# A change to a kernel

A Trainium2 kernel in raw Bass. Each change is traced through the code before it is run; then its result is given, and at the end why.

## The inputs

The reference program's inputs, by name, type and shape:

~~~text
x: float32 [625, 768]
src: int32 [10000]
dst: int32 [10000]
edge_type_34: int32 [10000]
edge_type_8: int32 [10000]
L0_gnn_W1: float32 [8, 768, 768]
L0_gnn_root1: float32 [768, 768]
L0_gnn_b1: float32 [768]
L0_gnn_W2: float32 [8, 768, 768]
L0_gnn_root2: float32 [768, 768]
L0_gnn_b2: float32 [768]
L1_gnn_W_rel: float32 [34, 768, 768]
L1_gnn_W_root: float32 [768, 768]
L1_gnn_b_rgcn: float32 [768]
L1_gnn_W_gcn: float32 [768, 768]
L1_gnn_b_gcn: float32 [768]
L2_gnn_W1: float32 [768, 768]
L2_gnn_a_src1: float32 [8, 96]
L2_gnn_a_dst1: float32 [8, 96]
L2_gnn_b1: float32 [768]
L2_gnn_W2: float32 [768, 768]
L2_gnn_a_src2: float32 [1, 768]
L2_gnn_a_dst2: float32 [1, 768]
L2_gnn_b2: float32 [768]
L3_gnn_W: float32 [64, 64]
L3_gnn_attn_l: float32 [1, 12, 64]
L3_gnn_attn_r: float32 [1, 12, 64]
L3_gnn_W_res: float32 [64, 64]
~~~

## The kernel

This version passes the check below. Parts that the changes do not touch are left out, as marked.

~~~python
from contextlib import ExitStack
import concourse.bass as bass
from concourse import mybir
ALU = mybir.AluOpType
ACT = mybir.ActivationFunctionType
AX = mybir.AxisListType
F32 = mybir.dt.float32
F32R = mybir.dt.float32r
F16 = mybir.dt.float16
I32 = mybir.dt.int32
P = 128
N, D, E = 625, 768, 10000
NG = -(-N // P)
NP = NG * P
LAST = N - (NG - 1) * P
KT = D // P
HALF = D // 2
# ... lines 18 to 21 left out
H2, C2 = 8, 96
# ... lines 23 to 30 left out
GB = 6
# ... lines 32 to 38 left out
CW = NP // 2
EPS = 1e-5
ds = bass.ds
def gnn_kernel(nc, a, out):
    ctx = ExitStack()
    with ctx:
# ... lines 45 to 49 left out
        hT_hi = sb("hT_hi", [P, KT, NP], F32R)
        hT_lo = sb("hT_lo", [P, KT, NP], F32R)
# ... lines 52 to 61 left out
        with nc.sbuf_tensor("arena_head", [P, 1280], F32):
            with nc.sbuf_tensor("mrow", [P, 2, NP], F32R) as mrow:
# ... lines 64 to 66 left out
        arena = sb("arena", [P, 6528 + GB * D])
        cg_hi, cg_lo = (arena_r[:, 4608 + NG * NP * i:4608 + NG * NP * (i + 1)].rearrange("p (g n) -> p g n", g=NG) for i in range(2))
        raw = arena[:, 0:4608].rearrange("p (b k n) -> p b k n", b=2, k=KT)
        ust = arena[:, 4608:6528].rearrange("p (g n) -> p g n", g=NG)
        gat = arena[:, 6528:6528 + GB * D].rearrange("p (b n) -> p b n", b=GB)
        ring = arena[:, 6528 - (RB - GB) * D:6528 + GB * D].rearrange("p (b n) -> p b n", b=RB)
        rowS = arena[:, 0:1280].rearrange("p (b n) -> p b n", b=2)
        zt = arena[:, 2560:5760].rearrange("p (b n) -> p b n", b=NG)
# ... lines 75 to 80 stand in the diff
                pass
        with nc.sbuf_tensor("onehot_r", [P, MB, P], F32R) as onehot_r:
            pass
        onehot = sb("onehot", [P, MB, P])
        late_hi, late_lo = (t[:].rearrange("p k n -> p (k n)")[:, 0:MB * D].rearrange("p (b n) -> p b n", b=MB)
                            for t in (hT_hi, hT_lo))
        def parts_of(ph):
            return (late_hi, late_lo) if ph == 2 else (msg[:, 0], msg[:, 1])
        cl_hi, cl_lo = (t[:].rearrange("p j k n -> p (j k n)")[:, 0:NG * NP].rearrange("p (g n) -> p g n", g=NG) for t in (w_hi, w_lo))
        counts = sb("counts", [P, 2, NG, NP])
# ... lines 91 to 97 left out
        vec = sb("vec", [P, 2, D])
# ... lines 99 to 103 left out
        has, rank, key, urow = (ctw[:, NP * i:NP * (i + 1)] for i in range(4))
        ov_f = ctw[0:1, NP * 4:NP * 4 + 4 * TO * R1].rearrange("p (a b) -> p a b", a=4)
        ov_cmp = gat[0:1].rearrange("p b n -> p (b n)").bitcast(F16)[:, 0:NV * TO * R1].rearrange("p (a b) -> p a b", a=NV)
        hasT = counts[:, 1].rearrange("p g n -> p (g n)")[:, NP * 4 + 4 * TO * R1:NP * 4 + 4 * TO * R1 + NG * R1]
        src_rows = h[:, 0:2 * TC, :]
        hc = [[t[:].rearrange("p k n -> p (k n)")[:, KT * TC * P * i:KT * TC * P * (i + 1)].rearrange("p (k n) -> p k n", k=KT)
               for t in (hT_hi, hT_lo)] for i in range(2)]
        hv_hi, hv_lo = (t[:].rearrange("p k n -> p (k n)")[:, 0:KT * P].rearrange("p (k n) -> p k n", k=KT)
                        for t in (hT_hi, hT_lo))
# ... lines 113 to 173 left out
        ident = sb("ident", [P, P])
        iota = sb("iota", [P, P + 2])
        iota16 = sb("iota16", [P, NP + 1], F16)
# ... lines 177 to 184 left out
        al_all = sb("al", [P, NG * 4 * H3])
# ... lines 186 to 190 left out
        bd = arena[:, 8832:9088].rearrange("p (k n) -> p k n", k=2)
        bd_hi = sb("bd_hi", [P, 2, P], F32R)
        bd_lo = sb("bd_lo", [P, 2, P], F32R)
        sc_f = arena[:, 9600:9600 + SCW]
        bd_sum = arena[:, 9856:9856 + P]
        sc_p = arena[:, 10000:10000 + D]
        w64 = arena[0:64, 9088:9344].rearrange("p (k n) -> p k n", k=2)
        ps = ctx.enter_context(nc.psum_tensor("ps", [P, 8, 512], F32))
        psf = ps[:].rearrange("p b n -> p (b n)")
        U = nc.dram_tensor("U", [R1 * NP, D], F32, kind="Internal").ap()
        UMAIN = R1 * TO * P
        urow_d = nc.dram_tensor("urow_d", [R1 * NP, 1], F32, kind="Internal").ap()
        h_d = nc.dram_tensor("h_d", [NP, D], F32, kind="Internal").ap()
        kinv_d = nc.dram_tensor("kinv_d", [NP, R0 + R1], F32, kind="Internal").ap()
        rows_d = nc.dram_tensor("rows_d", [3, 2 * H3, NP], F32, kind="Internal").ap()
        S = {n: sem(n) for n in (
            "x_dma edges_in nop w64_in consts vec_ok ln_var ln_std ln_h hT_tp hT_hi hT_lo "
            "w_hi w_first w_lo steps evac pool_idx msg_oh msg_hi msg_lo agg_pe acc_out "
            "srt_rs srt_ps srt_rhs srt_mm srt_tab cnt_oh cnt_pe k_inv kinv_st w_pr w_done "
            "key_ok key_tp ov_ok urow_st urow_ok u_zero l_oh l_pe l_ix h_st hc_tp hc_hi hc_lo "
            "v_in v_hi v_lo v_mm v_ev "
            "c_oh c_pe ct_tp ct_cp ct_lo deg_ok deg_sq gcn_y gcn_mm gcn_ev x_ok ln_c ln_cc ct_ln cl_hi "
            "elu_v elu_m elu_e bd_tp bd_ok ft_mm ft_ev chain").split()}
        w_in = [sem("w_in0"), sem("w_in1")]
        v_in = [sem("v_in0"), sem("v_in1")]
        u_st = [sem(f"u_st{g}") for g in range(NG)]
        hc_in = [sem("hc_in0"), sem("hc_in1")]
        vw_in = [[sem(f"vw_in{k}{j}") for j in range(2)] for k in range(2)]
        v_st = [sem(f"v_st{j}") for j in range(2)]
# ... lines 220 to 226 stand in the diff
        Q_C1, Q_C2 = 0, 2 * (R0 + 1)
        Q_L1 = 2 * Q_C2
        Q_GCN = Q_L1 + 2 * (R1 + 1)
        Q_G1, Q_G2 = Q_GCN + 2, Q_GCN + 4
        Q_END = Q_G2 + 2
        Q_REL = Q_L1 + 2
        S_REL = NG * Q_REL
        S_SKIP = 2 * R1 * (NG - TC)
        Q_SPLIT = {Q_G1: Q_G2, Q_G2: Q_END}
        ST_C1, ST_C2, ST_L1 = 0, 2 * R0, 4 * R0
        def terms(b):
            return ps[:, 4 * b:4 * b + 2, 0:NP // 2]
# ... lines 239 to 250 left out
        assert ZN * ZR >= UMAIN - R0 * NP
# ... lines 252 to 259 left out
        def sums(c0, g=None):
            if g is None:
                return ps[:, 0:NG, :] if c0 == 0 else psf[:, 512 * NG:512 * NG + 256 * NG].rearrange("p (g n) -> p g n", g=NG)
            return psf[:, ds(512 * g, 512)] if c0 == 0 else psf[:, ds(512 * NG + 256 * g, 256)]
        @block.sync
        def _(sp):
# ... lines 266 to 276 left out
            def store(it, o, r, hf):
                for g in range(NG):
                    sp.wait_ge(S["evac"], 5 * (o + 2 * it) + g + 3)
                    sp.dma_start(U[ds(r * NP + g * P, P), hf * HALF:(hf + 1) * HALF], ust[:, g, :]).then_inc(u_st[g], 16)
            def phase(Wr, root, o, nr, after):
# ... lines 282 to 296 left out
                if o == Q_C2:
# ... lines 298 to 300 left out
                    sp.dma_start(urow_d.rearrange("(r n) o -> r (n o)", n=NP), urow).then_inc(S["urow_st"], 16)
# ... lines 302 to 309 left out
            def vector(name, v):
                if v >= 2:
                    sp.wait_ge(S["vec_ok"], v - 1)
# ... lines 313 to 317 left out
                sp.dma_start(vec[:, v % 2, :], src.partition_broadcast(P)).then_inc(v_in[v % 2], 16)
# ... lines 319 to 338 left out
            def store_rel(it, j):
                for g in range(TC):
                    sp.wait_ge(S["evac"], S_REL + 2 * TC * it + TC * j + g + 3)
# ... lines 342 to 362 left out
            each_further(sp, n_ov, further_w)
            sp.wait_ge(S["w_lo"], Q_REL + 2 * R1 + 2)
            sp.wait_ge(S["v_lo"], n_ov * 2 + 2)
            for k in range(2):
                load(0, Q_GCN + k, halves(a["L1_gnn_W_gcn"], k))
            vector("L1_gnn_b_gcn", 3)
            for k in range(2):
# ... lines 370 to 387 stand in the diff
                        spread(rows_d[n, ds(2 * it + j + 2, 1), :], j, rowS, s[f"rs{j}"])
                    for j in range(2):
                        sp.wait_ge(s["z_ok"], 5 * (2 * it + j) + 5)
                        spread(rows_d[n, ds(2 * it + j + 2 + H, 1), :], j, rowD, s[f"rd{j}"])
                if H > 1:
                    with sp.Fori(0, H // 2 - 1) as it:
                        pair(it)
# ... lines 395 to 416 left out
        def _(pool):
            pool.memset(x[:, NG - 1, :], 0.0).then_inc(S["consts"], 1)
            pool.memset(ident[:], 0.0).then_inc(S["consts"], 1)
# ... lines 420 to 426 left out
            pool.affine_select(out=ident[:], in_=ident[:], compare_op=ALU.not_equal, fill=1.0, base=0,
# ... lines 428 to 434 left out
            pool.iota(iota16[:], [[1, NP + 1]], base=0, channel_multiplier=0, allow_small_or_imprecise_dtypes=True).then_inc(S["consts"], 1)
            pool.iota(iota128[:], [[P, EC]], base=0, channel_multiplier=0, allow_small_or_imprecise_dtypes=True).then_inc(S["consts"], 1)
            def indices(table, it, j, k):
                pool.tensor_copy(ixb[:, j:j + GB], ix[:, table, ds(GU * it + j, GB)]).then_inc(S["pool_idx"], 1)
                pool.wait_ge(S["pool_idx"], NT // GB * k + 2 * it + j // GB + 1)
                pool.sem_inc(S["nop"], 1)
# ... lines 441 to 471 left out
            for b in range(R1 // 2):
# ... lines 473 to 478 left out
                if b == 0:
                    pool.wait_ge(S["l_ix"], 2)
                    pool.indirect_dma_start(out=h[:, 2 * TC, :], out_offset=None, in_=h_d,
                                            in_offset=bass.IndirectOffsetOnAxis(ap=vidx[:], axis=0)).then_inc(S["v_in"], 16)
# ... lines 483 to 493 left out
            def further_rows(c, k, q):
                with pool.If(c + 1 < n_ov):
                    pool.wait_ge(S["l_ix"], c + 3)
                    pool.sem_inc(S["nop"], 1)
                    pool.indirect_dma_start(out=h[:, 2 * TC, :], out_offset=None, in_=h_d,
                                            in_offset=bass.IndirectOffsetOnAxis(ap=vidx[:], axis=0)).then_inc(S["v_in"], 16)
# ... lines 500 to 503 left out
            for j in range(2):
                pool.wait_ge(v_st[j], n_ov * 16 + 16)
                pool.sem_inc(S["nop"], 1)
            gathers(2)
        @block.scalar
        def _(act):
            cp, rl = ACT.Copy, ACT.Relu
            def split(it, o):
                act.wait_ge(w_in[o % 2], 16 * (it + o // 2 + 1))
                act.wait_ge(S["steps"], 5 * (o + 2 * it) + 5)
                act.activation(w_hi[:, o % 2], raw[:, o % 2], cp).then_inc(S["w_hi"], 1)
            def evac(it, o, g, dst, stored):
# ... lines 516 to 519 left out
                act.activation(dst, ps[:, (o + g) % 2, 0:HALF] if len(dst.shape) == 2 else
                               ps[:, (o + g) % 2, 0:HALF].rearrange("p (h c) -> p h c", h=dst.shape[1]), cp).then_inc(S["evac"], 1)
# ... lines 522 to 524 left out
            def transpose(k, fn):
                for kt in range(KT):
                    act.wait_ge(S["hT_tp"], KT * k + kt + 1)
                    b = 2 * (kt % TB)
                    act.activation(hT_hi[:, kt, :], psf[:, 512 * b:512 * b + NP], fn).then_inc(S["hT_hi"], 1)
# ... lines 530 to 545 left out
            def further_hi(k, q, j):
                act.wait_ge(vw_in[k][j], 16 * q + 16)
                act.activation(w_hi[:, j], raw_v[k][:, j], cp).then_inc(S["v_hi"], 1)
# ... lines 549 to 553 left out
            def relations(o, st):
# ... lines 555 to 560 left out
                def pair(it, last):
                    for rr in range(2):
                        for j in range(2):
                            end = last and rr == 1
                            if not (end and j == 1):
                                act.wait_ge(w_in[1 - j], 16 * (2 * it + rr + j + Q_REL // 2 + 1))
                                act.wait_ge(S["steps"], S_REL + 4 * TC * it + TC * (2 * rr + j) + 10)
                                act.activation(w_hi[:, 1 - j, 0:KT // 2], raw[:, 1 - j, 0:KT // 2], cp).then_inc(S["w_first"], 1)
                                act.activation(w_hi[:, 1 - j, KT // 2:KT], raw[:, 1 - j, KT // 2:KT], cp).then_inc(S["w_hi"], 1)
# ... lines 570 to 573 left out
                            for g in range(TC):
# ... lines 575 to 577 left out
                                act.activation(ust[:, TC * j + g, :], ps[:, g, 0:HALF], cp).then_inc(S["evac"], 1)
                                if last and k < NG:
                                    act.wait_ge(S["ct_tp"], k + 1)
                                    act.activation(CT[:, k, :], psf[:, 2048:2048 + NP], cp).then_inc(S["ct_cp"], 1)
# ... lines 582 to 587 left out
                act.wait_ge(S["evac"], S_REL + 2 * TC * R1 + 2)
# ... lines 589 to 592 left out
                act.sem_inc(S["evac"], S_SKIP)
            def further():
# ... lines 595 to 598 left out
                def tile(c, m, q):
                    r = act.value_load(ov[0:1, 0, ds(c, 1)], min_val=0, max_val=R1 - 1)
                    k = act.value_load(ov[0:1, 1, ds(c, 1)], min_val=0, max_val=TO - 1)
                    for j in range(2):
                        act.wait_ge(S["v_mm"], 2 * c + j + 1)
                        act.wait_ge(v_st[j], 16 * c + 16)
                        act.activation(ust[:, j, :], ps[:, 4 + j, 0:HALF], cp).then_inc(S["v_ev"], 1)
# ... lines 606 to 615 left out
                split(0, Q_GCN)
                act.wait_ge(S["deg_ok"], 1)
                act.activation(std[:], deg[:], ACT.Sqrt).then_inc(S["deg_sq"], 1)
            def messages(ph, t0=0, t1=NT):
                for t in range(t0, t1):
                    if t % TW == TW - 1:
# ... lines 622 to 624 left out
                        act.activation(parts_of(ph)[0][:, t // TW % MB, :], ring[:, n % RB, :], cp,
                                       scale=wgt[:, ph // 2, t:t + 1]).then_inc(S["msg_hi"], 1)
            def messages_root(ph, q):
                messages(ph, 0, ROOT_T)
                split(0, q)
                messages(ph, ROOT_T)
                act.wait_ge(S["evac"], 5 * (q - 2) + 2)
                act.sem_inc(S["evac"], 2 * NG)
            act.wait_ge(S["consts"], 15)
            act.sem_inc(S["evac"], 2)
            for j in range(2):
                act.sem_inc(v_st[j], 16)
            ln(0)
            split(0, 0)
# ... lines 639 to 650 left out
            transpose(3, cp)
            def counts_hi(s):
                act.wait_ge(S["deg_ok"], 2)
                act.activation(cg_hi[:, s, :], CT[:, s, :], cp).then_inc(S["ct_cp"], 1)
            def gcn_hi(k, g):
                act.wait_ge(S["steps"], 5 * (Q_GCN + k) + g + 11)
                act.activation(rg_hi[:, g, k * HALF:(k + 1) * HALF], ps[:, (Q_GCN + k + g) % 2, 0:HALF], cp,
                               scale=dinv[:, g:g + 1]).then_inc(S["gcn_y"], 1)
            split(0, Q_GCN + 1)
            for k in range(2):
                for g in range(NG):
                    if k == 0:
# ... lines 663 to 673 stand in the diff
            act.wait_ge(S["ln_c"], 1)
            act.activation(CT, CT, ACT.Ln).then_inc(S["ln_cc"], 1)
            dense(Q_G1, lambda g, k: R[:, g, 0:H2 * (C2 + 1)].rearrange("p (h c) -> p h c", c=C2 + 1)[:, 4 * k:4 * k + 4, 0:C2])
            def logs(n, ts=range(NG)):
                for t in ts:
                    act.activation(cl_hi[:, t, :], CT[:, t, :], cp).then_inc(S["cl_hi"], 1)
            def rows(n):
                H, s = HEADS[n][0], A[n]
                act.wait_ge(s["row_tp"], 1)
                act.activation(alT[0:2 * H, :], psf[0:2 * H, 1024:1024 + NP], cp).then_inc(s["row_cp"], 1)
            def head_rows(n, it, j, part):
                s = A[n]
                hd = 2 * it + j
                act.wait_ge(s["row_tp"], 2 * hd + part + 2 + (n == 2))
                c = slice(512 * part, min(512 * (part + 1), NP))
                act.activation(mrow[0:2, j, c], ps[0:2, 7, 0:c.stop - c.start], cp).then_inc(s["row_cp"], 1)
            def tiles_(n, out_tile):
                H, s = HEADS[n][0], A[n]
                def z(it, i):
# ... lines 693 to 696 left out
                    act.activation(zt[:, t, :], rowD[:, j % 2, :], rl,
                                   bias=AL[n][:, t, 3, ds(2 * it + j, 1)], scale=0.8).then_inc(s["z_ok"], 1)
                def e(it, i):
                    act.wait_ge(s["l_ok"], 10 * it + i + 1)
                    if H > 1:
                        act.wait_ge(s["o_mm"], 10 * it + i + 1)
                    act.activation(out_tile(i % 2, i % NG), zt[:, i % NG, :], ACT.Exp,
                                   bias=AL[n][:, i % NG, 2, ds(2 * it + i // NG, 1)]).then_inc(s["p_ok"], 1)
                def heads(it, m, last):
                    for i in range(m):
# ... lines 707 to 712 left out
                        if H > 1 and i == 2 and not first:
# ... lines 714 to 718 left out
                if H == 1:
                    heads(0, NG, True)
                else:
                    heads(0, 2 * NG, False)
                    with act.Fori(1, H // 2 - 1) as it:
                        heads(it, 2 * NG, False)
# ... lines 725 to 734 stand in the diff
                c = slice(k * HALF, (k + 1) * HALF)
                act.activation(R[:, :, c], R[:, :, c], ACT.Exp).then_inc(S["elu_e"], 1)
            split(0, Q_G2)
            transpose(5, cp)
            dense(Q_G2, lambda g, k: R[:, g, k * HALF:(k + 1) * HALF])
            def spread(row, bank, done, k):
                act.wait_ge(A[1]["row_st"], k)
                act.activation(row[:, 0, :].rearrange("p (b n) -> p b n", b=2), ps[:, bank:bank + 2, 0:CW], cp).then_inc(done, 16)
            logs(1, range(3))
            rows(1)
# ... lines 745 to 750 left out
            tiles_(1, lambda b, t: h[:, t, 0:NP])
            ln(3)
            transpose(6, rl)
            act.wait_ge(A[2]["row_tp"], 1)
            act.activation(alT[0:2 * H3, 0:CW], ps[0:2 * H3, 3, 0:CW], cp)
            act.activation(alT[0:2 * H3, CW:NP], ps[0:2 * H3, 7, 0:CW], cp).then_inc(A[2]["row_cp"], 1)
            for g in range(NG):
                act.wait_ge(S["ft_mm"], g + 1)
                src = psf[:, 512 * FT_BANK[g % 2]:512 * (FT_BANK[g % 2] + 3)].rearrange("p (t k n) -> p t k n", t=KT, k=2)
                act.activation(R[:, g, :].rearrange("p (t h c) -> p t h c", t=KT, c=C3 + 1)[:, :, :, 0:C3],
                               src[:, :, 0, :].rearrange("p t (h c) -> p t h c", c=C3), cp).then_inc(S["ft_ev"], 1)
                act.activation(h[:, g, :].rearrange("p (t n) -> p t n", t=KT), src[:, :, 1, :], cp).then_inc(S["ft_ev"], 1)
# ... lines 763 to 767 left out
        def _(dve):
            n_chain = [0]
            def link(ins):
                n_chain[0] += 1
                ins.then_inc(S["chain"], 1)
                dve.wait_ge(S["chain"], n_chain[0])
# ... lines 774 to 777 left out
            def ln(i, groups=range(NG)):
                for g in groups:
# ... lines 780 to 787 left out
                for g in range(NG):
                    dve.tensor_scalar(h[:, g, :], x[:, g, :], mv[:, g, 0:1], rstd[:, g:g + 1],
                                      ALU.subtract, ALU.mult).then_inc(S["ln_h"], 1)
            def transpose(k, relu):
                for kt in range(KT):
                    dve.wait_ge(S["hT_hi"], KT * k + kt + 1)
                    b = 2 * (kt % TB)
                    src, hi = psf[:, 512 * b:512 * b + NP], hT_hi[:, kt, :].bitcast(F32)
                    if relu:
                        dve.scalar_tensor_tensor(hT_lo[:, kt, :], src, 0.0, hi, ALU.max, ALU.subtract).then_inc(S["hT_lo"], 1)
                    else:
                        dve.tensor_tensor(hT_lo[:, kt, :], src, hi, ALU.subtract).then_inc(S["hT_lo"], 1)
            def split(it, o):
                dve.wait_ge(S["w_hi"], o + 2 * it + 1)
                dve.tensor_tensor(w_lo[:, o % 2], raw[:, o % 2], w_hi[:, o % 2].bitcast(F32), ALU.subtract).then_inc(S["w_lo"], 1)
            def sort(between):
# ... lines 804 to 836 left out
                for s in range(EC // RC):
# ... lines 838 to 848 left out
                    dve.tensor_tensor(val_hi[0:EP, b], oh_hi[0:EP].unsqueeze(2).to_broadcast([EP, RC, 4, NT]),
                                      vals[:, c0:c0 + RC, :].unsqueeze(3).to_broadcast([EP, RC, 4, NT]), ALU.mult).then_inc(S["srt_rhs"], 1)
# ... lines 851 to 879 left out
            def weigh(it, j):
# ... lines 881 to 883 left out
                dve.tensor_tensor(kg, kg, oh_r[:, t, :], ALU.mult).then_inc(S["w_pr"], 1)
                dve.wait_ge(S["w_pr"], 2 * it + j + 1)
                dve.tensor_reduce(wgt[:, 0, t], kg[:, :, 0:R0], AX.X, ALU.add)
                dve.tensor_reduce(wgt[:, 1, t], kg[:, :, R0:R0 + R1], AX.X, ALU.add).then_inc(S["w_done"], 1)
# ... lines 888 to 898 left out
            def messages(ph, t0=0, t1=NT):
                hi, lo = parts_of(ph)
                def low(t):
# ... lines 902 to 904 left out
                    dve.scalar_tensor_tensor(lo[:, b, :], ring[:, (NT * ph + t) % RB, :], wgt[:, ph // 2, t:t + 1],
                                             hi[:, b, :].bitcast(F32), ALU.mult, ALU.subtract).then_inc(S["msg_lo"], 1)
                for t in range(t0, t1):
# ... lines 908 to 912 left out
                    else:
                        dve.tensor_scalar(onehot[:, b, :], iota[:, 1:P + 1], tab[:, 1, t:t + 1], wgt[:, ph // 2, t:t + 1],
                                          ALU.is_equal, ALU.mult).then_inc(S["msg_oh"], 1)
# ... lines 916 to 923 left out
            def sources():
# ... lines 925 to 933 left out
                dve.sem_inc(S["key_ok"], 1)
# ... lines 935 to 962 left out
            def bias(o, v, j):
                if j == 0:
                    dve.wait_ge(v_in[v % 2], 16 * (v // 2 + 1))
                dve.wait_ge(S["evac"], 5 * (o + j + 1) + 2)
# ... lines 967 to 985 left out
            def relations(o, v, stride, side):
# ... lines 987 to 995 left out
                bias(o, v, 1).then_inc(S["vec_ok"], 1)
                dve.wait_ge(S["vec_ok"], v + 1)
# ... lines 998 to 1031 left out
            def further():
# ... lines 1033 to 1044 left out
                dve.sem_inc(S["deg_ok"], 1)
            def head_weights():
# ... lines 1047 to 1054 left out
                dve.sem_inc(S["bd_ok"], 1)
            def phase(o, nr, v, stride=0, side=None):
# ... lines 1057 to 1112 left out
                if side:
                    dve.wait_ge(v_in[v % 2], 16 * (v // 2 + 1))
                    dve.tensor_tensor(x[:], x[:], vec[:, v % 2, :].unsqueeze(1).to_broadcast([P, NG, D]), ALU.add).then_inc(S["vec_ok"], 1)
                    dve.wait_ge(S["vec_ok"], v + 1)
# ... lines 1117 to 1119 left out
            def sums_out(ph):
# ... lines 1121 to 1123 left out
                if ph == 0:
                    dve.wait_ge(v_in[0], 16)
# ... lines 1126 to 1135 left out
                if ph == 0:
                    dve.wait_ge(S["acc_out"], 1)
                    dve.sem_inc(S["vec_ok"], 1)
            dve.wait_ge(S["consts"], 15)
            dve.sem_inc(S["w_lo"], 2)
            dve.sem_inc(S["w_done"], 2)
            dve.sem_inc(S["hc_lo"], 1)
            dve.sem_inc(S["v_lo"], 2)
# ... lines 1144 to 1165 left out
            split(0, Q_GCN + 1)
            def own_edge(op):
                for g in range(NG):
                    d = CT[:, g, P * g:P * (g + 1)]
                    ins = dve.tensor_tensor(d, d, ident[:], op)
                link(ins)
            own_edge(ALU.add)
            dve.sem_inc(S["deg_ok"], 1)
            dve.wait_ge(v_in[1], 32)
            for k in range(2):
                for g in range(NG):
                    cols = slice(k * HALF, (k + 1) * HALF)
                    dve.wait_ge(S["gcn_y"], NG * k + g + 1)
                    dve.scalar_tensor_tensor(rg_lo[:, g, cols], ps[:, (Q_GCN + k + g) % 2, 0:HALF], dinv[:, g:g + 1],
                                             rg_hi[:, g, cols].bitcast(F32), ALU.mult, ALU.subtract).then_inc(S["evac"], 1)
# ... lines 1181 to 1183 left out
                    else:
                        ins = dve.tensor_tensor(x[:, g, :], x[:, g, :], vec[:, 1, :], ALU.add)
            ins.then_inc(S["vec_ok"], 1)
            dve.wait_ge(S["vec_ok"], 4)
            own_edge(ALU.subtract)
            split(0, Q_G1)
            for i in range(2 * NG):
                c, j = i // NG, i % NG
                cols = slice(c * HALF, (c + 1) * HALF)
# ... lines 1193 to 1196 left out
                dve.scalar_tensor_tensor(x[:, j, cols], ps[:, 2 + i % GA, 0:HALF], dinv[:, j:j + 1], x[:, j, cols],
                                         ALU.mult, ALU.add).then_inc(S["gcn_ev"], 1)
                if i == NG - 1:
                    dve.tensor_scalar(C, C, 0.0, NEG, ALU.is_equal, ALU.mult)
            dve.wait_ge(S["gcn_ev"], 2 * NG)
            ln(2, (NG - 1,))
            transpose(4, True)
            dve.wait_ge(S["hT_tp"], 5 * KT)
            link(dve.tensor_scalar(h[:, :, 0:NP], CT, 0.0, NEG, ALU.is_equal, ALU.mult))
            dve.tensor_scalar(CT, CT, 1.0, None, ALU.max).then_inc(S["ln_c"], 1)
            split(0, Q_G1 + 1)
            dve.wait_ge(S["ln_cc"], 1)
            dve.tensor_tensor(CT, CT, h[:, :, 0:NP], ALU.add).then_inc(S["ct_ln"], 1)
# ... lines 1210 to 1234 stand in the diff
                    ins = dve.tensor_tensor(cl_lo[:, t, :], CT[:, t, :], cl_hi[:, t, :].bitcast(F32), ALU.subtract)
                if NG - 1 in ts:
                    ins.then_inc(A[n]["cl_ok"], 1)
            def maximum(n, it, j, groups):
                s = A[n]
                hd = 2 * it + j
                first = isinstance(it, int) and it == 0
                m = mz[:, j, :].unsqueeze(2)
                d = AL[n][:, :, 1, ds(hd, 1)]
                for g in groups:
                    if g == 0:
                        dve.wait_ge(s[f"rs{j}"], 16 * it + 16)
                        if not first or j:
                            dve.wait_ge(s["mx"], 8 * hd)
                    if g >= 3:
                        dve.wait_ge(s["mx"], 8 * hd + g - 2)
                    dve.sem_inc(S["nop"], 1)
                    dve.tensor_tensor_reduce(mx_scr[g % 3], rowS[:, j, :], C[:, g, :], 1.0, -3.0e38, ALU.add, ALU.max,
                                             mxt[:, j, g:g + 1]).then_inc(s["mx"], 1)
                if NG - 1 in groups:
                    dve.wait_ge(s["mx"], 8 * hd + 5)
                    dve.tensor_tensor(m, mxt[:, j, :].unsqueeze(2), d, ALU.add).then_inc(s["mx"], 1)
                    dve.wait_ge(s["mx"], 8 * hd + 6)
                    dve.scalar_tensor_tensor(m, m, 0.2, m, ALU.mult, ALU.max).then_inc(s["mx"], 1)
                    if not first:
                        dve.wait_ge(s["row_tp"], 2 * hd - 1 + (n == 2))
                    dve.wait_ge(s["mx"], 8 * hd + 7)
                    dve.sem_inc(S["nop"], 1)
                    dve.scalar_tensor_tensor(mpart[:, j, :, 0:1], d, 0.2, m, ALU.mult, ALU.subtract)
                    dve.scalar_tensor_tensor(mcol[:, j, :].unsqueeze(2), d, 0.2, m, ALU.mult, ALU.subtract).then_inc(s["mx"], 1)
                    dve.wait_ge(s["mx"], 8 * hd + 8)
                    dve.tensor_tensor(mpart[:, j, :, 1:2], mcol[:, j, :].unsqueeze(2), mpart[:, j, :, 0:1].bitcast(F32),
                                      ALU.subtract).then_inc(s["mx_ok"], 1)
# ... lines 1268 to 1275 left out
            def head_out(n, it, j, put, steps):
                H, c = HEADS[n]
# ... lines 1278 to 1282 left out
                dve.tensor_scalar(rz[:, j, :].unsqueeze(2), o[:, :, c:c + 1], 1e-16, None, ALU.add if n == 0 else ALU.max).then_inc(s["o_r"], 1)
                dve.wait_ge(s["o_r"], base + 1)
                dve.reciprocal(rz[:, j, :], rz[:, j, :]).then_inc(s["o_r"], 1)
                dve.wait_ge(s["o_r"], base + 2)
                put(hd, o[:, :, 0:c], rz[:, j, :].unsqueeze(2).to_broadcast([P, NG, c]), s, base)
            def all_heads(n, put, steps, beside=None):
                H = HEADS[n][0]
                def pair(it, first, last):
                    for i in range(2 * NG):
                        logits(n, it, i)
                        if i % NG < 3 and not last:
                            maximum(n, it + 1, i // NG, ((0, 1), (2, 3), (4,))[i % NG])
                        if i == 3 and not first:
                            head_out(n, it - 1, 1, put, steps)
# ... lines 1297 to 1303 stand in the diff
                pair(H // 2 - 1, False, True)
                if beside:
                    beside()
                head_out(n, H // 2 - 1, 1, put, steps)
            dve.tensor_copy(ident_r[:], ident[:])
            dve.tensor_scalar(ones_r[:], ident[:], 0.0, 1.0, ALU.mult, ALU.add)
# ... lines 1310 to 1316 stand in the diff
                    dve.wait_ge(v_in[0], 64)
                dve.wait_ge(A[0]["o_ev"], H2 // 2 * (k + 1) + 2)
                dve.sem_inc(S["nop"], 1)
                link(dve.tensor_tensor(h[:, :, c], h[:, :, c], vec[:, 0, c].unsqueeze(1).to_broadcast([P, NG, HALF]), ALU.add))
                dve.tensor_scalar(R[:, :, c], h[:, :, c], 0.0, None, ALU.min).then_inc(S["elu_m"], 1)
                dve.wait_ge(S["elu_m"], k + 1)
                link(dve.tensor_scalar(h[:, :, c], h[:, :, c], 0.0, None, ALU.max))
            def elu(k):
                c = slice(k * HALF, (k + 1) * HALF)
# ... lines 1326 to 1328 left out
            all_heads(0, lambda hd, o, r, s, base: dve.tensor_tensor(h[:, :, ds(hd * C2, C2)], o, r, ALU.mult).then_inc(s["o_ev"], 1), 2,
                      lambda: elu_parts(0))
            elu_parts(1)
            dve.sem_inc(S["vec_ok"], 1)
# ... lines 1333 to 1337 left out
            split(0, Q_G2)
            split(0, Q_G2 + 1)
            dve.wait_ge(S["w_lo"], Q_G2 + 4)
            dve.memset(mrow[:].bitcast(F32), 0.0)
            for k in range(2):
                dve.wait_ge(v_in[(7 + k) % 2], 16 * ((7 + k) // 2 + 1))
            first = n_chain[0]
            for i in range(4 * NG):
                c, g, k = i // (2 * NG), i // 2 % NG, i % 2
                cols = slice(c * HALF, (c + 1) * HALF)
                if k == 0:
                    dve.wait_ge(S["evac"], 5 * (Q_G2 + c) + g + 3)
                if i >= 4:
                    dve.wait_ge(S["chain"], first + i - 3)
                dve.sem_inc(S["nop"], 1)
                n_chain[0] += 1
                dve.tensor_tensor_reduce(arena[:, 2560 + HALF * (i % 4):2560 + HALF * (i % 4 + 1)], R[:, g, cols], vec[:, (7 + k) % 2, cols], 1.0,
                                         AL[1][:, g, 2 + k, :] if c else 0.0, ALU.mult, ALU.add,
                                         AL[1][:, g, k if c else 2 + k, :]).then_inc(S["chain"], 1)
            dve.wait_ge(S["chain"], n_chain[0])
            dve.sem_inc(A[1]["al_ok"], 1)
            dve.sem_inc(S["vec_ok"], 2)
            for k, slope in ((2, 0.2), (3, 0.8)):
                ins = dve.tensor_scalar(AL[1][:, :, k, :], AL[1][:, :, 0, :], slope, None, ALU.mult)
            link(ins)
            logs(1, range(4))
            maximum(1, 0, 0, range(NG))
# ... lines 1365 to 1367 left out
            dve.wait_ge(v_in[1], 80)
            link(dve.tensor_tensor(x[:], x[:], vec[:, 1, :].unsqueeze(1).to_broadcast([P, NG, D]), ALU.add))
            dve.sem_inc(S["vec_ok"], 1)
            def score_weights():
                link(dve.tensor_tensor(bd_sum, bd_hi[:, 0].bitcast(F32), bd_lo[:, 0].bitcast(F32), ALU.add))
                link(dve.memset(sc_f, 0.0))
                for k in range(2):
                    dve.wait_ge(v_in[k], 16 * 6)
# ... lines 1376 to 1381 left out
                dve.sem_inc(A[2]["al_ok"], 1)
# ... lines 1383 to 1400 left out
            dve.wait_ge(A[2]["row_tp"], 2)
# ... lines 1402 to 1405 left out
            dve.sem_inc(A[2]["al_ok"], 1)
            def residual(hd, o, r, s, base):
                t = kinv[:]
                cols = ds(hd * C3, C3)
                dve.tensor_tensor(t, o, r, ALU.mult).then_inc(s["o_r"], 1)
                dve.wait_ge(s["o_r"], base + 3)
                dve.tensor_tensor(t, t, h[:, :, cols], ALU.add).then_inc(s["o_r"], 1)
                dve.wait_ge(s["o_r"], base + 4)
# ... lines 1414 to 1416 left out
            dve.sem_inc(S["x_ok"], 1)
        @block.tensor
        def _(pe):
            def transpose(k, half_done=None):
                for kt in range(KT):
                    b = 2 * (kt % TB)
                    if k == 3 and kt == 2:
                        pe.wait_ge(S["acc_out"], 6)
                    if half_done is not None and kt % (KT // 2) == 0:
                        pe.wait_ge(half_done, kt // (KT // 2) + 1)
                    if kt >= TB:
                        pe.wait_ge(S["hT_lo"], KT * k + kt - TB + 1)
                    for g in range(NG):
                        ins = pe.transpose(psf[:, 512 * b + P * g:512 * b + P * (g + 1)], h[:, g, P * kt:P * (kt + 1)], ident[:])
                    ins.then_inc(S["hT_tp"], 1)
            def step(it, o, g):
                s = 5 * (o + 2 * it) + g
                if g == 0:
                    pe.wait_ge(S["w_lo"], o + 2 * it + 3)
                pe.wait_ge(S["evac"], s + 1)
                acc = ps[:, (o + g) % 2, 0:HALF]
                product(acc, (hT_hi, hT_lo), o % 2, slice(P * g, P * (g + 1))).then_inc(S["steps"], 1)
# ... lines 1439 to 1464 left out
            def messages(ph, q, i):
                def root(j, g):
                    if g == 0:
                        pe.wait_ge(S["w_lo"], q - 2 + j + 3)
                    rows = slice(P * g, P * (g + 1))
# ... lines 1470 to 1476 left out
                pe.wait_ge(S["evac"], 5 * (q if ph == 2 else q - 2) + 2)
# ... lines 1478 to 1582 left out
            def keys():
# ... lines 1584 to 1587 left out
                pe.transpose(ps[0:1, 3, R1 * NG:R1 * (NG + 1)], rank[:, NP - 1:NP], ident[0:R1, 0:R1]).then_inc(S["key_tp"], 1)
# ... lines 1589 to 1609 left out
            def further_turned(c):
                pe.wait_ge(S["v_in"], 16 * c + 16)
# ... lines 1612 to 1616 left out
            def relations(stride, side):
# ... lines 1618 to 1643 left out
                def pair(it, sides, last=False):
                    for rr in range(2):
                        for j in range(2):
                            for g in range(TC):
# ... lines 1648 to 1652 left out
                                pe.wait_ge(S["evac"], S_REL + 4 * TC * it + k + 1)
                                product(ps[:, g, 0:HALF], hc[rr], j, slice(P * g, P * (g + 1))).then_inc(S["steps"], 1)
# ... lines 1655 to 1670 left out
                pe.wait_ge(S["evac"], S_REL + 2 * TC * R1 + 2)
                pe.sem_inc(S["steps"], S_SKIP)
            def further():
                pe.wait_ge(S["ct_cp"], NG)
                n_ov = pe.value_load(ov[0:1, 0, NV:NV + 1], min_val=0, max_val=NV)
                def tile(c, m, q):
                    pe.wait_ge(S["hc_lo"], 3 * R1 + 2 * c + 3)
                    for j in range(2):
# ... lines 1679 to 1681 left out
                        product(ps[:, 4 + j, 0:HALF], (hv_hi, hv_lo), j, slice(0, P)).then_inc(S["v_mm"], 1)
# ... lines 1683 to 1687 left out
            pe.sem_inc(S["l_pe"], 2)
            pe.sem_inc(S["hc_tp"], 6)
            pe.sem_inc(S["v_ev"], 2)
            pe.sem_inc(S["steps"], 10)
            pe.sem_inc(S["c_pe"], 2)
            pe.sem_inc(S["agg_pe"], RB)
# ... lines 1694 to 1696 left out
            pe.wait_ge(S["hT_lo"], KT)
# ... lines 1698 to 1701 left out
            pe.wait_ge(S["hT_lo"], 2 * KT)
# ... lines 1703 to 1708 left out
            pe.wait_ge(S["hT_lo"], 3 * KT)
# ... lines 1710 to 1715 left out
            pe.wait_ge(S["hT_lo"], 4 * KT)
            for k in range(2):
                for g in range(NG):
                    step(0, Q_GCN + k, g)
            for i in range(2 * NG):
                c, j = i // NG, i % NG
                if j == 0:
                    pe.wait_ge(S["evac"], 5 * (Q_GCN + c + 1) + 2)
# ... lines 1724 to 1726 left out
                for s in range(NG):
                    if i == 0:
                        pe.wait_ge(S["ct_lo"], s + 1)
                    for l, r in ((cg_hi, rg_hi), (cg_hi, rg_lo), (cg_lo, rg_hi)):
                        ins = pe.matmul(ps[:, 2 + i % GA, 0:HALF], l[:, s, P * j:P * (j + 1)], r[:, s, c * HALF:(c + 1) * HALF],
                                        start=(n == 0), stop=(n == 3 * NG - 1))
                        n += 1
# ... lines 1734 to 1743 stand in the diff
                for g in range(NG):
# ... lines 1745 to 1750 stand in the diff
                pe.wait_ge(s["mx_ok"], hd + 1)
                for g in range(4 * part, min(4 * (part + 1), NG)):
                    ins = pe.transpose(ps[0:2, 7, P * (g % 4):P * (g % 4 + 1)], mpart[:, hd % 2, g, :].bitcast(F32), ident[:])
                ins.then_inc(s["row_tp"], 1)
            def log_terms(n, it, i):
                s = A[n]
                j, t = i // NG, i % NG
                if t == 0:
                    pe.wait_ge(s["row_cp"], 2 * (2 * it + j) + 3)
                if not (isinstance(it, int) and it == 0 and i < 2):
                    pe.wait_ge(s["l_ok"], 10 * it + i - 1)
                for m, (l, r) in enumerate(((ident_r, cl_hi[:, t]), (ident_r, cl_lo[:, t]), (ones_r, mrow[:, j]))):
                    for b in range(2):
                        ins = pe.matmul(terms(i % 2)[:, b, :], l[:], r[:, NP // 2 * b:NP // 2 * (b + 1)], start=(m == 0), stop=(m == 2), skip_group_check=True)
# ... lines 1765 to 1770 left out
            def tiles_(n):
                H, c = HEADS[n]
                s = A[n]
                for m in ("o_mm", "o_ev"):
                    pe.sem_inc(s[m], 2)
                first_terms(n)
                for hd in range(H):
                    for t in range(NG):
                        k = NG * hd + t
                        if k + 2 < NG * H:
# ... lines 1781 to 1786 left out
                        for g in range(NG):
                            ins = pe.matmul(ps[:, 2 + hd % 2, (c + 1) * g:(c + 1) * (g + 1)], pt[:, k % 2, P * g:P * (g + 1)],
                                            R[:, t, (c + 1) * hd:(c + 1) * (hd + 1)], start=False, stop=(t == NG - 1), skip_group_check=True)
                        ins.then_inc(s["o_mm"], 1)
                        if t == 1 and hd and hd + 1 < H:
                            head_rows(n, hd + 1, 1)
                        if t == 2 and hd + 2 < H:
# ... lines 1794 to 1803 stand in the diff
            for k in range(2):
                for g in range(NG):
                    step(0, Q_G2 + k, g)
            rows(1)
            pe.wait_ge(A[1]["row_cp"], 1)
            for k, bank in ((0, 6), (1, 2)):
                for b in range(2):
                    ins = pe.matmul(ps[:, bank + b, 0:CW], ident[0:2, k:k + 1].to_broadcast([2, P]), alT[0:2, CW * b:CW * (b + 1)],
                                    start=True, stop=True)
                ins.then_inc(A[1]["row_st"], 1)
# ... lines 1814 to 1828 left out
            def score_rows():
                pe.wait_ge(A[2]["al_ok"], 1)
                for b in range(2):
                    n = 0
                    for kt in range(KT):
                        for l, r in ((sc_hi, hT_hi), (sc_lo, hT_hi), (sc_hi, hT_lo)):
# ... lines 1835 to 1837 left out
                ins.then_inc(A[2]["row_tp"], 1)
            def score_columns():
                pe.wait_ge(A[2]["row_cp"], 1)
                for g in range(NG):
                    ins = pe.transpose(ps[:, 7, 2 * H3 * g:2 * H3 * (g + 1)], alT[0:2 * H3, P * g:P * (g + 1)], ident[0:2 * H3, 0:2 * H3])
                ins.then_inc(A[2]["row_tp"], 1)
            pe.wait_ge(S["ln_h"], 4 * NG)
            transpose(6)
            pe.wait_ge(S["hT_lo"], 7 * KT)
            pe.wait_ge(S["bd_ok"], 1)
            score_rows()
            for g in range(NG):
# ... lines 1850 to 1853 left out
                rows_ = slice(P * g, P * (g + 1))
# ... lines 1855 to 1859 left out
            pe.wait_ge(A[2]["al_ok"], 2)
# ... lines 1861 to 1872 left out
    for name, value in inputs.items():
# ... lines 1874 to 1880 left out
~~~

## The check

Each version is built for the chip and then run in the instruction-level simulator with its race detector on. The run must end, and the outputs must be finite and agree with the reference within bounds. A version can fail by a data race, a semaphore race, a deadlock, NaN or inf, wrong values, a read of memory that it has not written, or a refusal by the build. The simulator fills memory that was never written with NaN and refuses most reads of bytes that still belong to an earlier tile. The race detector takes semaphore waits and drains, with what follows from them, as order. Queue order serves between TensorE's matmuls and transposes, except in the row-tile case below; on another engine it does not order a compute instruction's write after an earlier compute instruction's read, whatever the distance. It also counts as data races, when nothing orders them, two engines on one PSUM bank and 32-partition quadrant, reads included; two matmuls from different row tiles of one tiling mode into one bank and quadrant; and two Pool instructions in which different Q7 cores both read or both write the same 16 partitions, the cores being counted from each operand's start partition. A wait on an engine's compute instruction covers its earlier compute instructions. Most reads of SBUF or PSUM bytes last written under another tensor's name are refused, padding included.

## Change 1, to the kernel above

~~~diff
--- before.py
+++ after.py
@@ -75,6 +75,8 @@
         pt = arena[:, 5760:7040].rearrange("p (b n) -> p b n", b=2)
         alT = arena[0:2 * H3, 7680:8320]
         rowD = arena[:, 8320:9600].rearrange("p (b n) -> p b n", b=2)
+        def rows_half(k):
+            return arena[0:2 * H2, 5760:6400] if k else alT[0:2 * H2, :]
         mx_scr = [arena[:, o:o + NP] for o in (7040, 9600, 10240)]
         with nc.sbuf_tensor("ident_r", [P, P], F32R) as ident_r:
             with nc.sbuf_tensor("ones_r", [P, P], F32R) as ones_r:
@@ -220,7 +222,7 @@
         k_in = [sem("k_in0"), sem("k_in1")]
         g_in = [sem(f"g_in{b}") for b in range(RB)]
         A = [{m: sem(f"{m}_{n}") for m in ("al_ok row_tp row_cp row_st rs0 rd0 mx mx_ok cl_ok c_ok z_ok l_ok p_ok o_mm o_ev"
-                                           + (" rs1 rd1 o_r" if n != 1 else "")).split()} for n in range(3)]
+                                           + (" rs1 rd1 o_r" if n != 1 else "") + (" row_tb row_cb" if n == 0 else "")).split()} for n in range(3)]
         FT_BANK = (4, 0)
         HEADS = ((H2, C2), (1, D), (H3, C3))
         AL = [al_all[:, 0:NG * 4 * H].rearrange("p (g k h) -> p g k h", g=NG, k=4) for H, _ in HEADS]
@@ -370,18 +372,30 @@
                 load(0, Q_G1 + k, halves(a["L2_gnn_W1"], k))
             def spread(row, j, buf, done):
                 sp.dma_start(buf[:, j, :], row.rearrange("o n -> (o n)").partition_broadcast(P)).then_inc(done, 16)
+            def store_half(k):
+                for i in range(2):
+                    r = slice(H2 * i + H2 // 2 * k, H2 * i + H2 // 2 * (k + 1))
+                    sp.dma_start(rows_d[0, r, :], rows_half(k)[r, :]).then_inc(A[0]["row_st"], 16)
             def attention(n, v, bias):
                 H, s = HEADS[n][0], A[n]
                 if H > 1:
                     sp.wait_ge(s["row_cp"], 1)
-                    sp.dma_start(rows_d[n, 0:2 * H, :], alT[0:2 * H, :]).then_inc(s["row_st"], 16)
-                    sp.wait_ge(s["row_st"], 16)
+                    if n == 0:
+                        store_half(0)
+                        sp.wait_ge(s["row_st"], 32)
+                    else:
+                        sp.dma_start(rows_d[n, 0:2 * H, :], alT[0:2 * H, :]).then_inc(s["row_st"], 16)
+                        sp.wait_ge(s["row_st"], 16)
                     for j in range(2):
                         spread(rows_d[n, j:j + 1, :], j, rowS, s[f"rs{j}"])
                     for j in range(2):
                         spread(rows_d[n, H + j:H + j + 1, :], j, rowD, s[f"rd{j}"])
                 if bias is not None:
                     vector(bias, v)
+                if n == 0:
+                    sp.wait_ge(s["row_cb"], 1)
+                    store_half(1)
+                    sp.wait_ge(s["row_st"], 64)
                 def pair(it):
                     for j in range(2):
                         sp.wait_ge(s["row_cp"], 2 * (2 * it + j) + 2)
@@ -663,11 +677,16 @@
                         counts_hi(g)
                     gcn_hi(k, g)
             split(0, Q_G1)
+            def row_half(k):
+                act.wait_ge(A[0]["row_tp"] if k == 0 else A[0]["row_tb"], 1)
+                act.activation(rows_half(k), psf[0:2 * H2, 1024:1024 + NP], cp).then_inc(A[0]["row_cb" if k else "row_cp"], 1)
             def dense(q, dst):
                 for k in range(2):
                     if q + k + 1 < Q_SPLIT[q]:
                         split(0, q + k + 1)
                     for g in range(NG):
+                        if q == Q_G1 and k and g == 1:
+                            row_half(0)
                         evac(0, q + k, g, dst(g, k), None)
             ln(2)
             transpose(4, rl)
@@ -725,10 +744,11 @@
                     heads(H // 2 - 1, 2 * NG, True)
             act.wait_ge(S["ct_ln"], 1)
             logs(0)
-            rows(0)
             for j in range(2):
                 for part in range(2):
                     head_rows(0, 0, j, part)
+            row_half(1)
+            act.wait_ge(A[0]["row_st"], 64)
             tiles_(0, lambda b, t: pt[:, b, :])
             for k in range(2):
                 act.wait_ge(S["elu_m"], k + 1)
@@ -1210,25 +1230,23 @@
             def heads_of(n, g):
                 H, c = HEADS[n]
                 return R[:, g, 0:H * (c + 1)].rearrange("p (h c) -> p h c", c=c + 1) if H > 1 else R[:, g, 0:c].unsqueeze(1)
-            def scores(n, v, parts):
-                H, c = HEADS[n]
-                for k in range(2):
-                    dve.wait_ge(v_in[(v + k) % 2], 16 * ((v + k) // 2 + 1))
-                for g, h0, h1, done, value in parts:
-                    dve.wait_ge(done, value)
-                    t = [arena[:, 2560 + 1280 * k:2560 + 1280 * k + (h1 - h0) * c].rearrange("p (h c) -> p h c", c=c) for k in range(2)]
-                    for k in range(2):
-                        ins = dve.tensor_tensor(t[k], heads_of(n, g)[:, h0:h1, 0:c],
-                                                vec[:, (v + k) % 2, h0 * c:h1 * c].rearrange("p (h c) -> p h c", c=c), ALU.mult)
+            def scores(k, groups):
+                h0, h1 = H2 // 2 * k, H2 // 2 * (k + 1)
+                for g in groups:
+                    dve.wait_ge(S["evac"], 5 * (Q_G1 + k) + g + 3)
+                    t = [arena[:, 2560 + 1280 * i:2560 + 1280 * i + HALF].rearrange("p (h c) -> p h c", c=C2) for i in range(2)]
+                    for i in range(2):
+                        ins = dve.tensor_tensor(t[i], heads_of(0, g)[:, h0:h1, 0:C2],
+                                                vec[:, i, k * HALF:(k + 1) * HALF].rearrange("p (h c) -> p h c", c=C2), ALU.mult)
                     link(ins)
-                    for k in range(2):
-                        ins = dve.tensor_reduce(AL[n][:, g, k, h0:h1], t[k], AX.X, ALU.add)
+                    for i in range(2):
+                        ins = dve.tensor_reduce(AL[0][:, g, i, h0:h1], t[i], AX.X, ALU.add)
                     link(ins)
-                dve.sem_inc(A[n]["al_ok"], 1)
-                dve.sem_inc(S["vec_ok"], 2)
-                for k, slope in ((2, 0.2), (3, 0.8)):
-                    ins = dve.tensor_scalar(AL[n][:, :, k, :], AL[n][:, :, 0, :], slope, None, ALU.mult)
-                link(ins)
+                if NG - 1 in groups:
+                    dve.sem_inc(A[0]["al_ok"], 1)
+                    for i, slope in ((2, 0.2), (3, 0.8)):
+                        ins = dve.tensor_scalar(AL[0][:, :, i, h0:h1], AL[0][:, :, 0, h0:h1], slope, None, ALU.mult)
+                    link(ins)
             def logs(n, ts=range(NG)):
                 for t in ts:
                     dve.wait_ge(S["cl_hi"], NG * n + t + 1)
@@ -1297,7 +1315,8 @@
                         if i == NG + 3:
                             head_out(n, it, 0, put, steps)
                 for j in range(2):
-                    maximum(n, 0, j, range(NG))
+                    if n:
+                        maximum(n, 0, j, range(NG))
                 pair(0, True, False)
                 with dve.Fori(1, H // 2 - 1) as it:
                     pair(it, False, False)
@@ -1310,7 +1329,16 @@
             dve.memset(R[:, :, 0:H2 * (C2 + 1)].rearrange("p g (h c) -> p g h c", c=C2 + 1)[:, :, :, C2:C2 + 1], 1.0).then_inc(S["bd_ok"], 1)
             dve.wait_ge(S["w_lo"], Q_G1 + 4)
             dve.memset(mrow[:].bitcast(F32), 0.0)
-            scores(0, 4, [(g, H2 // 2 * k, H2 // 2 * (k + 1), S["evac"], 5 * (Q_G1 + k) + g + 3) for k in range(2) for g in range(NG)])
+            link(dve.memset(AL[0][:, :, 0:2, H2 // 2:H2], 0.0))
+            for i in range(2):
+                dve.wait_ge(v_in[i], 48)
+            scores(0, range(NG))
+            dve.wait_ge(A[0]["row_tp"], 1)
+            scores(1, range(NG - 1))
+            for j in range(2):
+                maximum(0, 0, j, range(NG))
+            scores(1, (NG - 1,))
+            dve.sem_inc(S["vec_ok"], 2)
             def elu_parts(k):
                 c = slice(k * HALF, (k + 1) * HALF)
                 if k == 0:
@@ -1734,10 +1762,12 @@
                 ins.then_inc(S["gcn_mm"], 1)
             pe.wait_ge(S["ln_h"], 3 * NG)
             transpose(4)
-            pe.wait_ge(S["hT_lo"], 5 * KT)
-            for k in range(2):
+            def row_half(k):
+                pe.wait_ge(A[0]["al_ok"], k + 1)
                 for g in range(NG):
-                    step(0, Q_G1 + k, g)
+                    ins = pe.transpose(psf[0:2 * H2, 1024 + P * g:1024 + P * (g + 1)],
+                                       AL[0][:, g, 0:2, :].rearrange("p k h -> p (k h)"), ident[:])
+                ins.then_inc(A[0]["row_tb" if k else "row_tp"], 1)
             def rows(n):
                 H, s = HEADS[n][0], A[n]
                 pe.wait_ge(s["al_ok"], 1)
@@ -1745,6 +1775,12 @@
                     ins = pe.transpose(psf[0:2 * H, 1024 + P * g:1024 + P * (g + 1)],
                                        AL[n][:, g, 0:2, :].rearrange("p k h -> p (k h)"), ident[:])
                 ins.then_inc(s["row_tp"], 1)
+            pe.wait_ge(S["hT_lo"], 5 * KT)
+            for k in range(2):
+                for g in range(NG):
+                    if k and g == 1:
+                        row_half(0)
+                    step(0, Q_G1 + k, g)
             def head_rows(n, hd, part):
                 s = A[n]
                 pe.wait_ge(s["row_cp"], 2 * hd + part + 1)
@@ -1794,10 +1830,11 @@
                             head_rows(n, hd + 2, 0)
             for n in range(3):
                 pe.sem_inc(A[n]["p_ok"], 10)
-            rows(0)
             for j in range(2):
                 for part in range(2):
                     head_rows(0, j, part)
+            row_half(1)
+            pe.wait_ge(A[0]["row_cb"], 1)
             tiles_(0)
             transpose(5, S["elu_v"])
             pe.wait_ge(S["hT_lo"], 6 * KT)
~~~

### Trace

1. Hunks in order.
 - `rows_half(k)`: `alT` rows 0:16 (arena 7680:8320), or arena 5760:6400, which is `pt[:, 0]`.
 - Semaphores `row_tb`, `row_cb` for n=0.
 - SP: two half stores to `rows_d[0]`; `row_st` reaches 32, then 64.
 - ACT: `row_half(0)` inside `dense(Q_G1)` at k=1, g=1. After the logs, `rows(0)` goes, and `row_half(1)` plus a `row_st` wait follow `head_rows`.
 - DVE: `scores(k, groups)` by half, `AL` memset, `maximum(0, 0, j)` moved before the last score group; `if n:` in `all_heads`.
 - PE: `row_half` between steps and after `head_rows`, psf 1024:1664 (banks 2 and 3).

2. Is there a cycle at the first half? DVE `scores(0, range(NG))` waits `evac` 5*Q_G1+g+3 for g=0..4. Those come from ACT's k=0 evacuations, ahead of its `row_half(0)`. PE issues the five k=0 steps and step (k=1, g=0), then waits `al_ok` 1. Step (1, 0) needs `evac` 5*(Q_G1+1)+1, met during k=0 evacuation given the initial 2. ACT evacuates (1, 0), then waits `row_tp` 1, which PE gives after `al_ok`. No link of that chain waits on a later one.

3. Can `maximum(0, 0, j)` before the last scores block? It waits `rs0` and `rs1` at 16. SP sends both after `row_cp` 1 and `row_st` 32, and before `vector(bias, v)`, whose `vec_ok` count DVE gives only after the last scores. So the spreads do not depend on DVE's later work. `scores(1, range(NG - 1))` waits evacuations g=0..3 of k=1; ACT and PE reach those of g=1..3 after `row_half(0)`. SP's lines just before `attention` are left out; no printed line there needs a later DVE step.

4. Second half: PE does four `head_rows`, then waits `al_ok` 2. `head_rows` needs `mx_ok` 1 and 2, both from the moved maxima. DVE then finishes group 4 and gives `al_ok` 2. ACT follows the same order: four `head_rows`, `row_half(1)` on `row_tb` 1, then `row_st` 64. SP has passed the bias load (`vec_ok` 4 plus 2), waits `row_cb` 1, stores and reaches 64. It terminates.

5. Do the counts still agree? `row_tp`: half 0 gives 1, the four head rows give 2 to 5. ACT's `2 * hd + part + 2` asks 2, 3, 4, 5. `row_cp`: 1 from half 0, then 2 to 5; PE asks `2 * hd + part + 1`, which is 1, 2, 3, 4. The later `maximum` for hd=2 asks `row_tp` 3, as before. The second half uses separate names, so it does not shift either count. `row_st` 32 is the full sum of the first two DMAs, and no further DMA is issued until SP has passed that wait. The Trainium skill's DMA page warns that DMAs sharing a semaphore mislead partial waits; here every wait takes the whole issued sum.

6. Are the rows right? The transposed row is 8*i+h. `store_half(0)` takes rows 0:4 and 8:12; `store_half(1)` takes 4:8 and 12:16. The first spreads read rows 0, 1, 8 and 9. Rows for heads 2 and up are read in `pair`, after `row_st` 64. The score columns `k * HALF` onward are 384 wide, four heads of 96, and `vec[:, i]` is waited for at 48, the third use of each buffer (v=4, 5). Values match the old product.

7. Does the first transpose read unwritten `AL` columns? It takes all 16 columns of `AL[0][:, g, 0:2, :]`. The linked `dve.memset(AL[0][:, :, 0:2, H2 // 2:H2], 0.0)` covers heads 4..7 and `scores(0)` covers 0..3, both before `al_ok` 1. `scores(1)` overwrites the zeros only after `dve.wait_ge(A[0]["row_tp"], 1)`, so that write after read is ordered.

8. PSUM banks 2 and 3: during the steps PE and ACT use banks 0 and 1 for `acc`. The earlier readers of 2 and 3 are the GCN evacuation and transpose 4; DVE's scores start after both in its program, and `al_ok` carries that to PE along with `hT_lo` 5*KT. PE's `row_half(1)` rewrites banks 2 and 3 after ACT's first read: `head_rows` has waited `row_cp` 1. `tiles_(0)` then uses the banks for sums only after `row_cb` 1. Terms in banks 0 and 1 follow the last evacuations, because ACT's `row_cb` instruction comes after them.

9. Arena bytes: does early `alT` or `rowD` land on live data? `cg_hi`/`cg_lo` cover 4608:11008 and are read by the GCN matmuls; ACT's `row_tp` wait covers PE's earlier matmuls, and SP's spreads follow through `row_cp`. DVE's `mx_scr` (7040, 9600, 10240) writes also follow `row_tp`. `rowS` 0:1280 lies over `raw` buffer 0; DVE passed `w_lo` Q_G1+4 before `al_ok` 1, which precedes the spread. Scratch 2560:2944 and 3840:4224 touches neither `rowS` nor `alT`.

10. `rows_half(1)` shares bytes with `pt[:, 0]`. ACT's first exp into `pt` follows `act.wait_ge(A[0]["row_st"], 64)`, so both DMA reads have landed. All 640 columns of 16 partitions are written first, under the arena's name. `alT` at 7680 has no overlap with `mx_scr[0]` ending at 7680.

11. Slopes: `AL` k=2, 3 for heads 4..7 are written after `al_ok` 2 is given. Could ACT read them early? ACT reads head 0's columns first; its `e` waits `l_ok`, a DVE instruction after the linked slopes, before any head from 4 on. Heads 0..3 have slopes linked before `maximum`, whose `mx_ok` reaches ACT through `row_tp` 2. `zt` over the score scratch is covered by `al_ok` 2, `row_tb`.

12. Legality and reuse: activations start at partition 0; the memset has three free dims in SBUF; DMA slices start at partitions 0, 4, 8 and 12, which a DMA may use. `logs(0)` overwrites `w_hi` only after ACT's last evacuation, which waited for the last step. `if n:` keeps n=2's initial maxima, while n=0 runs them once.

13. Weighing: no fault is met. The riskiest new access is the half-row staging in `pt`'s bytes, closed by ACT's wait for `row_st` 64; next is the zeroed `AL` half, closed by DVE's `row_tp` wait. The residue lies in left-out SP and `z` lines. The forecast is that the version passes.

Verdict before the run: it passes the check (chance of passing: 85 in 100).

### Result

The version passed the check. It also gave the right result on a Trainium2 chip.

## Why change 1 passed

A near version failed with a data race:

~~~text
RaceCondition: Single-core race (core 0)
WRITE(al) without proper synchronization with prior op READ(al) which is PE instruction #9135, but this WRITE is only synchronized with PE instructions through #9116.
Prior Instruction I-21852 :  PE Matmult wait:S[al_ok_0]>=1 out=[dt.float32@ps_set+1024:[[4096, 16], [1, 128]]] in=[dt.float32@ident_set:[[128, 128], [1, 128]], dt.float32@al_set:[[240, 128], [1, 16]]] start_tensor_calc=True stop_tensor_calc=True is_transpose=True tile_size=(128, 32) tile_position=(0, 0) 
[cut]
~~~

From that version to this one:

~~~diff
--- before.py
+++ after.py
@@ -686,5 +686,5 @@
                         split(0, q + k + 1)
                     for g in range(NG):
-                        if q == Q_G1 and k and g == 2:
+                        if q == Q_G1 and k and g == 1:
                             row_half(0)
                         evac(0, q + k, g, dst(g, k), None)
@@ -1334,8 +1334,9 @@
                 dve.wait_ge(v_in[i], 48)
             scores(0, range(NG))
-            scores(1, range(2))
+            dve.wait_ge(A[0]["row_tp"], 1)
+            scores(1, range(NG - 1))
             for j in range(2):
                 maximum(0, 0, j, range(NG))
-            scores(1, range(2, NG))
+            scores(1, (NG - 1,))
             dve.sem_inc(S["vec_ok"], 2)
             def elu_parts(k):
@@ -1778,5 +1779,5 @@
             for k in range(2):
                 for g in range(NG):
-                    if k and g == 2:
+                    if k and g == 1:
                         row_half(0)
                     step(0, Q_G1 + k, g)
~~~

The place that could most easily break is the reuse of `AL[0]`. PE's `row_half(0)` transposes all 16 columns of `AL[0][:, g, 0:2, :]`, heads 4 to 7 included, while DVE's `scores(1, ...)` soon writes those heads' columns. The rule, from the message and the stated check: a write after another engine's read needs a wait that covers that read.

`dve.wait_ge(A[0]["row_tp"], 1)` supplies it. `row_tp` is raised by the last of PE's five transposes, and a wait on an engine's compute instruction covers its earlier compute instructions. The zeroing `link(dve.memset(AL[0][:, :, 0:2, H2 // 2:H2], 0.0))` makes the early read a read of written bytes.

The near version ran `scores(1, range(2))` right after `scores(0, range(NG))` without that wait. Its message names the pair's read: a transpose waiting on `al_ok_0`, reading 16 columns of `al_set`, against a write of `al` ordered only through PE #9116, before #9135. There PE issued `row_half(0)` before step g=2, so the `evac` waits of groups 0 and 1 reached only earlier PE work. The writing instruction is not named; a `tensor_reduce` of `scores(1, range(2))` is likely.

The move from g == 2 to g == 1 shifts the transposes earlier; what it alone would do is not run.

The trace in hindsight. Step 7 decided it: the `row_tp` wait closes the pair that raced in the near version. The zeroed half, which the diff between the two versions leaves alone, only keeps the early read on written bytes.

Step 8 is right that the sums in banks 2 and 3 follow `row_cb` 1, but it is incomplete in "Terms in banks 0 and 1": `terms(b)` is `ps[:, 4 * b:4 * b + 2, ...]`, so terms use banks 4 and 5 as well. Its account of who used banks 2 and 3 earlier is partly unprinted.

Steps 3 and 9 rest partly on left-out SP lines, and step 11 on left-out `z` and `logits` lines; the pass settles those for the simulator, and the chip gave the right result.

To carry over. When a transpose of a whole buffer is moved ahead of the writes that finish the buffer, check that the unfinished columns hold written bytes and that a wait of the later writer covers the transposes.
